# A change to a kernel

A Trainium2 kernel in raw Bass. Each change is traced through the code before it is run; then its result is given, and at the end why.

## The inputs

From the reference program:

~~~python
kernel_name = 'mk_audio_tower_d2_tok_audfeat1024_r4_430b46'
~~~

The reference program's inputs, by name, type and shape:

~~~text
x: float32 [4, 128, 750]
L0_tok_W: float32 [256, 128]
L0_tok_b: float32 [256]
L0_attn_Wq: float32 [256, 256]
L0_attn_Wk: float32 [256, 256]
L0_attn_Wv: float32 [256, 256]
L0_ffn_wq: float32 [256, 256]
L0_ffn_wk: float32 [256, 256]
L0_ffn_wv: float32 [256, 256]
L0_ffn_wo: float32 [256, 256]
L0_ffn_w1: float32 [256, 1024]
L0_ffn_w2: float32 [1024, 256]
L0_ffn_w3: float32 [256, 1024]
L0_ffn_attn_norm_w: float32 [256]
L0_ffn_ff_norm_w: float32 [256]
L0_ffn_moe_norm_w: float32 [256]
L0_ffn_router_w: float32 [256, 8]
L0_ffn_ew1: float32 [8, 256, 256]
L0_ffn_ew2: float32 [8, 256, 256]
L0_ffn_ew3: float32 [8, 256, 256]
L1_attn_Wqkv: float32 [256, 768]
L1_attn_Wout: float32 [256, 256]
L1_ffn_w1: float32 [1024, 256]
L1_ffn_b1: float32 [1024]
L1_ffn_w2: float32 [256, 1024]
L1_ffn_b2: float32 [256]
~~~

## The kernel

This version passes the check below. Parts that the changes do not touch are left out, as marked.

~~~python
from contextlib import ExitStack
import concourse.bass as bass
from concourse import mybir
import numpy as np
F32 = mybir.dt.float32
F32R = mybir.dt.float32r
BF16 = mybir.dt.bfloat16
U32 = mybir.dt.uint32
I32 = mybir.dt.int32
ACT = mybir.ActivationFunctionType
ALU = mybir.AluOpType
AX_X = mybir.AxisListType.X
P = 128
B, C_IN, T = 4, 128, 750
D, KC = 256, 2
TT, NT = 125, 6
NTILES = B * NT
# ... lines 18 to 25 left out
        self.shared, self.name, self.per, self.used = shared, name, per, False
    @property
    def sem(self):
        self.used = True
        return self.shared.get(self.name)
    def at(self, i, k=None):
        return i * self.per + (self.per if k is None else k) + self.shared.left.get(self.name, FIRST)
class SharedSemaphores:
    def __init__(self, nc, stack):
        self.nc, self.stack, self.held, self.left, self.started = nc, stack, {}, {}, set()
    def get(self, name):
        if name not in self.held:
            self.held[name] = self.stack.enter_context(self.nc.semaphore(name))
        return self.held[name]
    def start(self, pool, counts):
        for c in counts.values():
            if c.name not in self.started:
                self.started.add(c.name)
                pool.sem_inc(self.get(c.name), FIRST)
# ... lines 45 to 48 left out
class Memory:
    def __init__(self, nc, stack, keep=None):
        self.nc, self.stack, self.keep = nc, stack, keep.keep if keep else stack
        self.shared = keep.shared if keep else SharedSemaphores(nc, stack)
    def sb(self, name, shape, dt):
        return self.stack.enter_context(self.nc.sbuf_tensor(name, shape, dt))
    def ps(self, name, shape):
        return self.stack.enter_context(self.nc.psum_tensor(name, shape, F32))
    def sem(self, name):
# ... lines 58 to 69 stand in the diff
    return [(t0 + (t1 - t0) * (i + 0.5) / len(steps), s) for i, s in enumerate(steps)]
class Trips:
# ... lines 72 to 81 left out
        self.before, n_before = order(1)
# ... lines 83 to 85 left out
        self.after, n_after = order(-1)
# ... lines 87 to 101 left out
def count_at(c, name, t, which, k=None):
# ... lines 103 to 105 left out
    return t * NT + (which * NT + i)
def split3(eng, out, lhs, rhs, first=True, last=True):
# ... lines 108 to 114 stand in the diff
        w_raw = m.sb("a_w_raw", [P, 3, KC, D], F32)
        wt_raw = m.sb("a_wt_raw", [P, KC, P], F32)
# ... lines 117 to 132 left out
        half = m.sb("a_half", [TT, NT], F32)
# ... lines 134 to 144 left out
        rden = m.sb("a_rden", [TT, NT], F32)
        probs = m.sb("a_probs", [TT, 2, T], F32)
# ... lines 147 to 165 stand in the diff
        steps += over(QK_AT - NT, QK_BY - NT, [("qk", (n, ec, s)) for n in range(2) for s in range(2) for ec in range(KC)])
        steps += [(QK_BY - NT, ("rotate", ()))] + over(CUT_AT - NT, CUT_BY - NT, [("cut", (s, n)) for s in range(2) for n in range(2)])
# ... lines 168 to 176 left out
        def at(name, t, which, k=None):
# ... lines 178 to 185 left out
        def flat(bank):
# ... lines 187 to 193 stand in the diff
            sp.dma_start(wt_raw[:], io["L0_tok_W"].rearrange("(c p) d -> p c d", p=P)).then_inc(load, 16)
            sp.dma_start(x_sb[:], io["x"].rearrange("b c t -> c b t")).then_inc(load, 16)
            for n, name in enumerate(("L0_attn_Wq", "L0_attn_Wk")):
                sp.dma_start(w_raw[:, n], io[name].rearrange("(p c) d -> p c d", c=KC)).then_inc(load, 16)
            sp.dma_start(w_raw[:, 2], io["L0_attn_Wv"].rearrange("(c p) d -> p c d", p=P)).then_inc(load, 16)
            for k in range(2):
                sp.dma_start(bias[:, k], io["L0_tok_b"].rearrange("(a d) -> a d", a=1).to_broadcast([TT, D]))\
                  .then_inc(load, 16)
            sp.dma_start(cos[:], io["cos_one"]).then_inc(load, 16)
            sp.dma_start(sin[:], io["sin_one"]).then_inc(load, 16)
            sp.dma_start(mask[:], io["mask_next"]).then_inc(load, 16)
            sp.dma_start(half[:], io["minus_half"]).then_inc(load, 16)
            sp.wait_ge(zeroed, 1)
            sp.wait_ge(load, loads)
            sp.dma_start(scratch["slots"][E_N * REGION:].rearrange("(j p) d -> p j d", p=P),
                         zeros[:].unsqueeze(1).to_broadcast([P, SPARE_TILES, D])).then_inc(cleared, 16)
        @block.tensor
        def _(pe):
            pe.wait_ge(load, loads)
            for ec in range(KC):
                mm = pe.transpose(ps[:, 0, ec * P:(ec + 1) * P], wt_raw[:, ec, :], ident[:])
            mm.then_inc(set_wT, 1)
            pe.wait_ge(set_scale, 1)
            for n in range(3):
# ... lines 218 to 221 left out
                mm.then_inc(set_wT, 1)
            pe.wait_ge(set_lo, 3)
# ... lines 224 to 227 left out
            def step(t, kind, which, args, p):
# ... lines 229 to 236 left out
                elif kind == "uT":
                    t0, t1 = UT[args[0]]
                    pe.wait_ge(c["u"].sem, at("u", t, which, t1))
# ... lines 240 to 301 left out
        def _(act):
# ... lines 303 to 306 left out
            def step(t, kind, which, args, p):
                bank = bank_of(t, p)
                if kind == "uT":
                    t0, t1 = UT[args[0]]
# ... lines 311 to 344 left out
        def _(pool):
            keep.shared.start(pool, c)
            pool.memset(decay[:], 0.9).then_inc(set_const, 1)
            pool.memset(zeros[:], 0.0).then_inc(zeroed, 1)
            pool.wait_ge(load, loads)
            pool.tensor_scalar(w_raw[:, 0], w_raw[:, 0], float(D) ** -0.5, None, ALU.mult).then_inc(set_scale, 1)
            def step(t, kind, which, args, p):
                if kind == "norm":
                    pool.wait_ge(c["ve"].sem, at("ve", t, which))
                    pool.tensor_tensor(rstd[:], rstd[:], half[:], ALU.pow).then_inc(c["rstd"].sem, 1)
                elif kind == "rotate":
                    for n in range(2):
                        pool.wait_ge(c["rope_mul"].sem, at("rope_mul", t, which, 8 * n + 8))
                        if n == 0:
                            pool.wait_ge(c["qk_lo"].sem, at("qk_lo", t, which, 0))
                        pool.tensor_tensor(rot[:, n, 0], prod[:, 0], prod[:, 1], ALU.subtract)\
                            .then_inc(c["rope_sum"].sem, 1)
                        pool.tensor_tensor(rot[:, n, 1], prod[:, 2], prod[:, 3], ALU.add)\
                            .then_inc(c["rope_sum"].sem, 1)
            trips.run(pool, step)
        @block.vector
        def _(dve):
            dve.wait_ge(set_wT, 1)
            dve.tensor_scalar(tok_wT[:], ps[:, 0, 0:D], 0.5, None, ALU.mult)
            for n in range(3):
                dve.wait_ge(set_hi, n + 1)
                dve.tensor_tensor(w_lo[:, n].rearrange("p k e -> p (k e)"), ps[:, 1 + n, :],
                                  w_hi[:, n].bitcast(F32).rearrange("p k e -> p (k e)"), ALU.subtract)\
                   .then_inc(set_lo, 1)
            dve.wait_ge(set_const, 1)
            def step(t, kind, which, args, p):
# ... lines 376 to 378 left out
                if kind == "ema":
                    rows = x_sb[:, t + which, :]
                    dve.tensor_scalar(xs[:], rows, 0.1, None, ALU.mult).then_inc(c["xs"].sem, 1)
# ... lines 382 to 408 left out
                elif kind == "uT":
                    (g,) = args
                    t0, t1 = UT[g]
# ... lines 412 to 463 left out
                    dve.sem_inc(free_sem(t, p), 1)
# ... lines 465 to 470 stand in the diff
SLOTS = ((0, 0), (0, 1), (1, 0), (1, 1), (0, 2), (2, 0))
STACK = len(SLOTS) * HD
ROWS = STACK + 3
E_N = 8
SLOT_TILES = (2 * B * T + E_N * P) // P
REGION = (T * B + 2 * P) // P * P
# ... lines 477 to 483 stand in the diff
        w_hi = m.sb(f"{L}_w_hi", [P, 3, KC, D], F32R)
        w_lo = m.sb(f"{L}_w_lo", [P, 3, KC, D], F32R)
        wo = m.sb(f"{L}_wo", [P, KC, D], F32)
        mask_w = 2 * TT + 2 if local else TT
        mask_q = m.sb(f"{L}_mask_q", [TT, mask_w], BF16)
        mask_k = m.sb(f"{L}_mask_k", [TT, mask_w], BF16)
        half = m.sb(f"{L}_half", [TT, NT], F32)
# ... lines 491 to 500 left out
        k_st = m.sb(f"{L}_k_st", [ROWS, H, T], BF16)
        v_ext = m.sb(f"{L}_v_ext", [TT, NT, H, 2 * HD], F32)
# ... lines 503 to 514 left out
        ps = m.ps(f"{L}_ps", [P, 8, BANK])
# ... lines 516 to 593 left out
        load = m.sem(f"{L}_load")
        set_w = m.sem(f"{L}_set_w")
        set_hi = m.sem(f"{L}_set_hi")
        set_const = m.sem(f"{L}_set_const")
# ... lines 598 to 602 left out
        UT = ((0, 2), (2, 4), (4, 6))
# ... lines 604 to 660 left out
        def at(name, t, which, k=None):
# ... lines 662 to 672 left out
        with ExitStack() as inner:
# ... lines 674 to 680 stand in the diff
                for n in range(3):
                    src = io["L1_attn_Wqkv"][:, n * D:(n + 1) * D] if local else io[names[n]]
                    sp.dma_start(raw[:, n], src.rearrange("(k p) e -> p k e", p=P)).then_inc(load, 16)
                src = io["L1_attn_Wout" if local else "L0_ffn_wo"]
                sp.dma_start(wo[:], src.rearrange("(k p) e -> p k e", p=P)).then_inc(load, 16)
                sp.dma_start(mask_q[:], io["mask_window_q" if local else "mask_causal_q"]).then_inc(load, 16)
                sp.dma_start(mask_k[:], io["mask_window_k" if local else "mask_causal_k"]).then_inc(load, 16)
                sp.dma_start(half[:], io["minus_half"]).then_inc(load, 16)
                if local:
                    sp.dma_start(cos[:], io["cos_heads"]).then_inc(load, 16)
                    sp.dma_start(sin[:], io["sin_heads"]).then_inc(load, 16)
                else:
                    sp.dma_start(r_raw[:], io["L0_ffn_router_w"].rearrange("(k p) e -> p k e", p=P)).then_inc(load, 16)
                    sp.dma_start(iota[:], io["expert_iota"]).then_inc(load, 16)
                    sp.dma_start(tiles[:], io["tile_iota"]).then_inc(load, 16)
                    sp.dma_start(before[:], io["before_me"]).then_inc(load, 16)
                    sp.dma_start(row_no[:], io["row_no"]).then_inc(load, 16)
                    sp.dma_start(norm_w[:], io["L0_ffn_attn_norm_w"].rearrange("(a d) -> a d", a=1)
                                 .to_broadcast([TT, D])).then_inc(load, 16)
                sp.wait_ge(load, n_loads)
            @block.scalar
            def _(act):
                for n in range(3):
                    act.wait_ge(set_w, n + 1)
                    act.activation(w_hi[:, n], rawp[:, n], ACT.Copy).then_inc(set_hi, 1)
                if not local:
                    act.wait_ge(load, n_loads)
                    act.activation(r_hi[:], r_raw[:], ACT.Copy).then_inc(set_hi, 1)
            @block.vector
            def _(dve):
                dve.wait_ge(load, n_loads)
                for n in range(3):
                    for k in range(KC):
                        src, dst = raw[:, n, k], rawp[:, n, k]
                        if n < 2:
                            src = src.rearrange("p (h d) -> p d h", d=HD)
                            dst = dst.rearrange("p (d h) -> p d h", d=HD)
                        mm = dve.tensor_scalar(dst, src, float(HD) ** -0.5 if n == 0 else 1.0, None, ALU.mult)
                    mm.then_inc(set_w, 1)
                for n in range(3):
                    dve.wait_ge(set_hi, n + 1)
                    dve.tensor_tensor(w_lo[:, n], rawp[:, n], w_hi[:, n].bitcast(F32), ALU.subtract)
                if not local:
# ... lines 724 to 738 stand in the diff
                if not (isinstance(t, int) and t == -1):
                    sp.wait_ge(c["sec_mm"].sem, at("sec_mm", t, 0, (g + 1) * N_SEC))
                for n, dst in enumerate((q_st, k_st)):
                    sp.dma_start(dst[0:STACK, g * HG:(g + 1) * HG], scratch["stacks"][n, :, g * HG:(g + 1) * HG])\
                      .then_inc(c[f"stacked{g}"].sem, 16)
            def step(t, kind, which, args, p):
                if kind == "cut":
# ... lines 746 to 749 left out
                    for k in range(3):
                        full = (n + 1) * (SPLITS if k == 0 else 1)
                        sp.wait_ge(c[f"part{k}"].sem, at(f"part{k}", t, which, full))
                        for row, slot in enumerate(SLOTS):
                            if slot[n] == k:
                                rows = scratch["stacks"][n, row * HD:(row + 1) * HD].rearrange("d h t -> (d h) t")
# ... lines 756 to 774 left out
        def _(pe):
# ... lines 776 to 779 left out
            def step(t, kind, which, args, p):
                if kind == "uT":
                    t0, t1 = UT[args[0]]
                    pe.wait_ge(c["u"].sem, at("u", t, which, t1))
# ... lines 784 to 840 left out
                elif kind == "turn":
                    g, k = args
                    t0, t1 = ((0, 4), (4, 6))[k]
# ... lines 844 to 926 left out
        def _(act):
            def step(t, kind, which, args, p):
                bank = bank_of(t, p)
                if kind == "uT":
                    k = args[0]
                    t0, t1 = UT[k]
# ... lines 933 to 1007 left out
        @block.gpsimd
        def _(pool):
            keep.shared.start(pool, c)
            def step(t, kind, which, args, p):
# ... lines 1012 to 1024 stand in the diff
                        pool.wait_ge(c["rope_mul"].sem, at("rope_mul", t, which, 8 * n + 8))
# ... lines 1026 to 1034 left out
                elif kind == "place":
                    pool.wait_ge(c["slots"].sem, at("slots", t, which, 1))
                    pool.tensor_tensor(pool_waiter[:], half[:, 0:1], half[:, 0:1], ALU.add)
# ... lines 1038 to 1048 left out
                elif kind == "rms":
                    pool.wait_ge(c["rms_ve"].sem, at("rms_ve", t, which))
                    pool.tensor_tensor(rms[:], rms[:], half[:], ALU.pow).then_inc(c["rms"].sem, 1)
# ... lines 1052 to 1055 left out
        def _(dve):
            links = [0]
            def link(ins):
                links[0] += 1
                ins.then_inc(tabling, 1)
                dve.wait_ge(tabling, links[0])
            def step(t, kind, which, args, p):
# ... lines 1063 to 1083 left out
                elif kind == "uT":
                    k = args[0]
                    t0, t1 = UT[k]
# ... lines 1087 to 1184 left out
                    dve.tensor_copy(slot_now[:], slot_f[:]).then_inc(c["slots"].sem, 1)
# ... lines 1186 to 1246 left out
                elif kind == "turn":
                    g, k = args
                    t0, t1 = ((0, 4), (4, 6))[k]
# ... lines 1250 to 1259 left out
                elif kind == "back":
                    (i,) = args
                    rows = ps[:TT, bank, :].rearrange("p (h w) -> p h w", w=2 * HD)
                    dve.reciprocal(rden[:, i], rows[:, :, HD]).then_inc(c["rden"].sem, 1)
# ... lines 1264 to 1308 left out
E_H = 256
FF = 1024
CT = 4
CN = CT * TT
NCH = B * T // CN
SL = FF // E_H
WF = 3 * KC * E_H
W_UP = 2 * KC * E_H
PRE = 2
# ... lines 1318 to 1337 stand in the diff
        hd = [m.sb(f"c_hd{k}", [P, 2, KC, CN], F32R) for k in range(2)]
# ... lines 1339 to 1352 stand in the diff
        with ExitStack() as inner:
            d = Memory(nc, inner, keep)
            dw_hi = d.sb("c_dw_hi", [P, SL, WF], F32R)
            dw_lo = d.sb("c_dw_lo", [P, SL, WF], F32R)
            ew_hi = d.sb("c_ew_hi", [P, E_N * WF], F32R)
            ew_lo = d.sb("c_ew_lo", [P, E_N * WF], F32R)
        with ExitStack() as inner:
            d = Memory(nc, inner, keep)
            d.sb("c_pad0", [P, SL, WF], F32)
            dw_raw = d.sb("c_dw_raw", [P, SL, WF], F32)
            d.sb("c_pad1", [P, E_N, WF], F32)
            ew_raw = d.sb("c_ew_raw", [P, E_N, WF], F32)
        with ExitStack() as inner:
            d = Memory(nc, inner, keep)
            d.sb("c_pad2", [P, 2 * SL, WF], F32)
# ... lines 1368 to 1374 stand in the diff
        gT = [[buf[:, 1, k * D:(k + 1) * D] for buf in (g_hi, g_lo)] for k in range(2)]
        def weight(e, lo, a, b):
            if e < SL:
                return (dw_lo if lo else dw_hi)[:, e, a:b]
            return (ew_lo if lo else ew_hi)[:, (e - SL) * WF + a:(e - SL) * WF + b]
        def raw(e, a, b):
            return dw_raw[:, e, a:b] if e < SL else ew_raw[:, e - SL, a:b]
        def outputs_before(j):
            return 16 * (j // 4)
        def made_after(n):
            ahead = [2 + (SL + E_N - 2) * k // (PRE_UNITS - 1) for k in range(PRE_UNITS)]
# ... lines 1386 to 1392 stand in the diff
                up = raw(e, 0, W_UP).rearrange("p (c k n) -> p c k n", c=KC, k=2)
                for k, name in enumerate(("1", "3")):
                    src = io[f"L0_ffn_w{name}"][:, e * E_H:(e + 1) * E_H] if e < SL else io[f"L0_ffn_ew{name}"][e - SL]
                    sp.dma_start(up[:, :, k], src.rearrange("(c p) n -> p c n", p=P)).then_inc(w_in[e], 16)
                src = io["L0_ffn_w2"][e * E_H:(e + 1) * E_H] if e < SL else io["L0_ffn_ew2"][e - SL]
                sp.dma_start(raw(e, W_UP, WF).rearrange("p (c n) -> p c n", c=KC),
                             src.rearrange("(c p) n -> p c n", p=P)).then_inc(w_in[e], 16)
            def hd_rows(c):
                if c >= 2:
                    sp.wait_ge(s["up_mm"], 2 * SL * (c - 1))
                for k in range(2):
                    sp.dma_start(hd[c % 2][:, k].bitcast(F32), scratch["hdT"][k, :, :, c * CN:(c + 1) * CN])\
                      .then_inc(hd_in[c % 2], 16)
# ... lines 1406 to 1414 stand in the diff
            weights(0)
            hd_rows(0)
            for e in range(1, SL):
                weights(e)
            sp.dma_start(half[:], io["minus_half"]).then_inc(s["const_in"], 16)
            sp.dma_start(ff_w[:], io["L0_ffn_ff_norm_w"].rearrange("(a d) -> a d", a=1).to_broadcast([TT, D]))\
              .then_inc(s["const_in"], 16)
            hd_rows(1)
# ... lines 1423 to 1435 stand in the diff
            for c in range(4, NCH):
                hd_rows(c)
        @block.tensor
        def _(pe):
            def head(n):
                c, e = n // SL, n % SL
                if c == 0:
                    pe.wait_ge(s["made_lo"], 2 * e + 1)
                if e == 0:
                    pe.wait_ge(hd_in[c % 2], 32 * (c // 2 + 1))
                for hc in range(2):
                    if n == PRE_UNITS:
                        pe.wait_ge(s["s_mul"] if hc else s["xlo"], SLOT_TILES)
# ... lines 1449 to 1456 left out
            def tail(n):
# ... lines 1458 to 1461 left out
                if e == 0 and c == PRE:
                    pe.wait_ge(s["ocp"], SLOT_TILES)
                if e == 0 and c >= 2:
                    pe.wait_ge(s["h_upd"], CT * (c - 1))
                for i in range(CT):
                    out = ps[:TT, 4 + 2 * (c % 2) + i // 2, (i % 2) * D:(i % 2 + 1) * D]
                    for hc in range(2):
# ... lines 1469 to 1471 left out
                        closes = e == SL - 1 and hc == 1
                        pe.matmul(out, hi, w_hi, start=opens, stop=False, skip_group_check=True)
                        pe.matmul(out, hi, w_lo, start=False, stop=False, skip_group_check=True)
# ... lines 1475 to 1487 stand in the diff
                offset[j] = pe.value_load(where[0:1, 0, j:j + 1], min_val=0, max_val=(E_N - 1) * WF)
# ... lines 1489 to 1491 left out
                for kc in range(KC):
                    mm = split3(pe, ps[:, 2 + j % 2, :], [x[:, kc * P:(kc + 1) * P] for x in xT[j % 2]],
                                [w[:, bass.ds(offset[j] + kc * 2 * E_H, 2 * E_H)] for w in (ew_hi, ew_lo)],
# ... lines 1495 to 1520 left out
            pe.wait_ge(s["made_lo"], 2 * (SL + E_N))
# ... lines 1522 to 1539 left out
        def _(act):
            def make(e):
                act.wait_ge(w_in[e], 48)
                for a, b in ((0, W_UP), (W_UP, WF)):
                    act.activation(weight(e, 0, a, b), raw(e, a, b), ACT.Copy).then_inc(s["made_hi"], 1)
            def unit(n):
                for hc in range(2):
                    act.wait_ge(s["up_mm"], 2 * n + hc + 1)
                    if n == PRE_UNITS:
                        act.wait_ge(s["t2"], SLOT_TILES)
                        act.wait_ge(o_out[2 + hc], stores_of(2 + hc))
# ... lines 1551 to 1553 left out
                for hc in range(2):
                    act.wait_ge(s["gated"], 2 * n + hc + 1)
                    if n == PRE_UNITS:
                        act.wait_ge(s["D_mm"], SLOT_TILES)
# ... lines 1558 to 1560 left out
            def squares(c):
                act.wait_ge(s["down_mm"], SL * (c + 1))
                for i in range(CT):
                    if c or i:
                        act.wait_ge(s["sq"], CT * c + i)
                    if c >= 2 and i == 0:
                        act.wait_ge(s["ve"], c - 1)
# ... lines 1568 to 1578 stand in the diff
                if j == 0:
                    act.wait_ge(s["g_lo"], 2 * PRE_UNITS)
# ... lines 1581 to 1583 left out
            def out_copy(j):
                act.wait_ge(s["D_mm"], j + 1)
                if j >= 4:
                    act.wait_ge(o_out[j % 4], outputs_before(j))
# ... lines 1588 to 1593 left out
            def x_high(j):
                act.wait_ge(s["t1"], j + 1)
                if j == 0:
                    act.wait_ge(s["down_mm"], PRE_UNITS)
# ... lines 1598 to 1622 left out
            for n in range(PRE_UNITS, UNITS):
# ... lines 1624 to 1626 left out
                if n in MOE_AT:
                    moe_squares(MOE_AT[n])
            squares(NCH - 1)
        @block.gpsimd
        def _(pool):
            def root(c):
                pool.wait_ge(s["ve"], c + 1)
# ... lines 1634 to 1640 stand in the diff
            for k in range(4):
# ... lines 1642 to 1654 stand in the diff
                    moe_root(MOE_AT[n])
# ... lines 1656 to 1667 stand in the diff
                touched[tile] = add_to_h.done = add_to_h.done + 1
                dve.tensor_tensor(h[:, tile, :], h[:, tile, :], src, ALU.add).then_inc(s["h_upd"], 1)
# ... lines 1670 to 1684 left out
            def variance(c):
                dve.wait_ge(s["sq"], CT * (c + 1))
                dve.tensor_scalar(rms[:, c % 2], ss[:, c % 2], 1.0 / D, LN_EPS, ALU.mult, ALU.add)\
# ... lines 1688 to 1693 stand in the diff
                       .then_inc(s["scaled"], 1)
                for i in range(CT):
                    out = ps[:TT, 4 + 2 * (c % 2) + i // 2, (i % 2) * D:(i % 2 + 1) * D]
# ... lines 1697 to 1711 stand in the diff
                return scaled_done[c]
# ... lines 1713 to 1721 stand in the diff
            def x_low(j):
# ... lines 1723 to 1728 left out
            def g_low(j):
# ... lines 1730 to 1736 stand in the diff
                unit(n)
                if n % SL == 2 and n > SL:
                    variance(n // SL - 1)
                for e in made_after(n):
                    make(e)
                if n % SL == 2 and n > SL:
                    finish(n // SL - 1)
# ... lines 1744 to 1767 left out
            dve.wait_ge(s["h_upd"], 2 * NTILES)
# ... lines 1769 to 1771 left out
def stage_quantised(nc, keep, io, h, ident):
    with ExitStack() as stack:
# ... lines 1774 to 1782 left out
        half = m.sb("e_half", [TT, NT], F32)
# ... lines 1784 to 1799 left out
        ps = m.ps("e_ps", [P, 8, BANK])
# ... lines 1801 to 1803 left out
        peaked, topped, scaled = m.sem("e_peaked"), m.sem("e_topped"), m.sem("e_scaled")
# ... lines 1805 to 1807 left out
        up_mm, gelu, hid_peak = m.sem("e_up_mm"), m.sem("e_gelu"), m.sem("e_hid_peak")
# ... lines 1809 to 1815 stand in the diff
            sp.dma_start(w2, io["L1_ffn_w2"].rearrange("(c p) f -> p c f", p=P)).then_inc(loaded, 16)
            sp.dma_start(b1[:], io["L1_ffn_b1"].rearrange("(p c) -> p c", c=FC)).then_inc(loaded, 16)
            sp.dma_start(b2[:], io["L1_ffn_b2"].rearrange("(a d) -> a d", a=1).to_broadcast([TT, D])).then_inc(loaded, 16)
            sp.dma_start(half[:], io["minus_half"]).then_inc(loaded, 16)
        @block.gpsimd
        def _(pool):
# ... lines 1822 to 1828 left out
            for b in range(B):
# ... lines 1830 to 1833 left out
                pool.tensor_tensor(rstd[:, cols], rstd[:, cols], half[:], ALU.pow).then_inc(rstd_ok, 1)
# ... lines 1835 to 1842 left out
            for c2 in range(NCH // 2):
                rows = h[:, c2 * 2 * CT:(c2 + 1) * 2 * CT, :]
# ... lines 1845 to 1847 left out
        def _(act):
            for k, w in ((W1, w1), (W2, w2)):
                act.wait_ge(scaled, k + 1)
                act.activation(w, w, ACT.Copy, scale=inv[:, k:k + 1], bias=ROUND).then_inc(w_shift, 1)
            for n in range(8):
                act.wait_ge(w_turned, n + 1)
                src = ps[:, n % 4, :].rearrange("p (c q) -> p c q", q=P)
                dst = w1T[:, n // 2, 4 * (n % 2):4 * (n % 2) + 4, :] if n < 4 else \
                    w2T[:, 2 * (n - 4):2 * (n - 4) + 2, :].rearrange("p c (k q) -> p (c k) q", q=P)
                act.activation(dst, src, ACT.Copy).then_inc(w_ready, 1)
            act.wait_ge(scaled, U + 1)
            for c in range(NCH):
                rows = u[:, c * CT:(c + 1) * CT, :]
                act.activation(rows, rows, ACT.Copy, scale=inv[:TT, U:U + 1], bias=ROUND).then_inc(u_shift, 1)
            act.wait_ge(biased, 1)
            with act.Fori(0, NCH) as c:
                for k in range(FC):
                    act.wait_ge(up_mm, c * FC + k + 1)
                    act.activation(hid[:, k, bass.ds(c * CN, CN)], ps[:, k, 0:CN], ACT.Gelu,
                                   scale=out_scale[:, 0:1], bias=b1s[:, k:k + 1]).then_inc(gelu, 1)
            act.wait_ge(scaled, HID + 1)
            with act.Fori(0, NCH) as c:
                rows = hid[:, :, bass.ds(c * CN, CN)]
                act.activation(rows, rows, ACT.Copy, scale=inv[:, HID:HID + 1], bias=ROUND).then_inc(q_shift, 1)
        @block.tensor
        def _(pe):
# ... lines 1874 to 1914 left out
        def _(dve):
            chain = m.sem("e_chain")
            links = [0]
            def link(ins):
                links[0] += 1
                ins.then_inc(chain, 1)
                dve.wait_ge(chain, links[0])
            def scale_of(k):
# ... lines 1923 to 1925 left out
                dve.reciprocal(inv[:, col], scale[:, col]).then_inc(scaled, 1)
# ... lines 1927 to 1953 left out
            dve.wait_ge(scaled, 3)
# ... lines 1955 to 1960 left out
            for c in range(NCH):
                dve.wait_ge(u_shift, c + 1)
                rows = u[:, c * CT:(c + 1) * CT, :]
                dve.tensor_scalar(rows, rows, -ROUND, None, ALU.add).then_inc(u_int, 1)
# ... lines 1965 to 1975 left out
            dve.wait_ge(scaled, 4)
# ... lines 1977 to 1997 left out
            dve.wait_ge(added, ADDED_FIRST + NTILES)
def audio_tower(nc, io, out):
    with ExitStack() as stack:
        keep = Memory(nc, stack)
        h = keep.sb("h", [TT, NTILES, D], F32)
        ident = keep.sb("ident", [P, P], F32)
# ... lines 2004 to 2010 stand in the diff
                    pool.memset(t[:], 0.0).then_inc(ready, 1)
                    pool.wait_ge(ready, 2 * k + 1)
                    pool.affine_select(out=t[:], in_=t[:], compare_op=ALU.not_equal, fill=1.0, base=0,
                                       pattern=[[-1, P]], channel_multiplier=1).then_inc(ready, 1)
                pool.wait_ge(ready, 4)
        chosen = keep.sb("chosen", [TT, NTILES, 2], F32)
        slot = keep.sb("slot", [TT, 2, NTILES], U32)
        where = keep.sb("where", [1, 2, SLOT_TILES], I32)
        routing = {"chosen": chosen, "slot": slot, "where": where, "sent": keep.sem("sent")}
        scratch = {"hdT": nc.dram_tensor("scratch_hdT", (2, P, KC, B * T), F32, kind="Internal").ap(),
                   "slots": nc.dram_tensor("scratch_slots", (SLOT_ROWS, D), F32, kind="Internal").ap(),
# ... lines 2022 to 2033 stand in the diff
                  .then_inc(stored, 16)
                sp.wait_ge(stored, 16)
# ... lines 2036 to 2069 left out
    arrays, io = {}, {}
# ... lines 2071 to 2073 left out
        io[name] = nc.dram_tensor(f"in_{name}_dram", a.shape, _mybir.dt.from_np(a.dtype), kind="ExternalInput").ap()
# ... lines 2075 to 2079 left out
~~~

## The check

Each version is built for the chip and then run in the instruction-level simulator with its race detector on. The run must end, and the outputs must be finite and agree with the reference within bounds. A version can fail by a data race, a semaphore race, a deadlock, NaN or inf, wrong values, a read of memory that it has not written, or a refusal by the build. The simulator fills memory that was never written with NaN and refuses most reads of bytes that still belong to an earlier tile.

## Change 1, to the kernel above

~~~diff
--- before.py
+++ after.py
@@ -58,12 +58,6 @@
         return self.keep.enter_context(self.nc.semaphore(name))
     def stage_sem(self, name):
         return self.stack.enter_context(self.nc.semaphore(name))
-    def give_back(self, sems):
-        with self.nc.Block() as block:
-            @block.gpsimd
-            def _(pool):
-                for sem in sems:
-                    pool.sem_clear(sem)
     def counts(self, **per):
         return {k: Count(self.shared, k, n) for k, n in per.items()}
 def over(t0, t1, steps):
@@ -108,7 +102,7 @@
     eng.matmul(out, lhs[0], rhs[0], start=first, stop=False)
     eng.matmul(out, lhs[0], rhs[1], start=False, stop=False)
     return eng.matmul(out, lhs[1], rhs[0], start=False, stop=last)
-def stage_tok_attn(nc, keep, io, h, ident, identb, scratch, cleared):
+def stage_tok_attn(nc, keep, sems, io, h, ident, identb, scratch, cleared):
     with ExitStack() as stack:
         m = Memory(nc, stack, keep)
         x_sb = m.sb("a_x", [P, B, T], F32)
@@ -147,19 +141,19 @@
         pT_hi = m.sb("a_pT_hi", [TT, 2, NT, TT], F32R)
         pT_lo = m.sb("a_pT_lo", [TT, 2, NT, TT], F32R)
         zeros = m.sb("a_zeros", [P, D], F32)
-        zeroed = m.sem("a_zeroed")
+        zeroed = Memory(nc, sems, keep).stage_sem("a_zeroed")
         ps = m.ps("a_ps", [P, 8, BANK])
         HALF = T // 2 + T // 2 % 2
         HALVES = ((0, HALF), (HALF, T))
         UT = ((0, 2), (2, 4), (4, 5), (5, 6))
         EMA_AT, TOK_AT, NORM_AT, UT_AT, QK_AT, QK_BY, CUT_AT, CUT_BY = 0.268, 0.4, 1.196, 1.4, 1.9, 5.116, 5.003, 5.6
         TURN_AT, WEIGH_AT, V_BY = 1.367, 2.091, 1.8
-        load = m.sem("a_load")
-        set_wT = m.sem("a_set_wT")
-        set_hi = m.sem("a_set_hi")
-        set_lo = m.sem("a_set_lo")
-        set_scale = m.sem("a_set_scale")
-        set_const = m.sem("a_set_const")
+        load = Memory(nc, sems, keep).stage_sem("a_load")
+        set_wT = Memory(nc, sems, keep).stage_sem("a_set_wT")
+        set_hi = Memory(nc, sems, keep).stage_sem("a_set_hi")
+        set_lo = Memory(nc, sems, keep).stage_sem("a_set_lo")
+        set_scale = Memory(nc, sems, keep).stage_sem("a_set_scale")
+        set_const = Memory(nc, sems, keep).stage_sem("a_set_const")
         steps = [(EMA_AT - NT, ("ema", ())), (NORM_AT - NT, ("norm", ()))]
         steps += over(TOK_AT - NT, NORM_AT - NT - 0.01, [("tok", (g,)) for g in range(3)])
         steps += over(UT_AT - NT, QK_AT - NT, [("uT", (g,)) for g in range(len(UT))])
@@ -187,7 +181,7 @@
             return ps[:, bank:bank + 2, :].rearrange("p b n -> p (b n)")
         def width(i):
             return min(T, (i + 2) * TT)
-        block = stack.enter_context(nc.Block())
+        block = stack.enter_context(nc.Block(no_gpsimd_drain=True))
         loads = 16 * 11
         @block.sync
         def _(sp):
@@ -465,6 +459,7 @@
             trips.run(dve, step)
             dve.wait_ge(c["h_upd"].sem, c["h_upd"].at(B - 1))
         keep.shared.close(c)
+        return [zeroed, load, set_wT, set_hi, set_lo, set_scale, set_const]
 H, HD = 16, 16
 HG = 4
 GROUPS = H // HG
@@ -477,7 +472,7 @@
 SPARE_TILES = SLOT_TILES - -(-2 * B * T // P)
 SLOT_ROWS = E_N * REGION + SPARE_TILES * P
 WINDOW = 128
-def stage_heads(nc, keep, io, h, ident, identb, local, routing=None, scratch=None):
+def stage_heads(nc, keep, io, h, ident, identb, local, routing=None, scratch=None, used=()):
     L = "d" if local else "b"
     with ExitStack() as stack:
         m = Memory(nc, stack, keep)
@@ -674,7 +669,7 @@
             raw = pv_sb[:].rearrange("p g t -> p (g t)")[:, 0:3 * KC * D].rearrange("p (n k e) -> p n k e", n=3, k=KC)
             rawp = o_full[:].rearrange("p (n k) e -> p n k e", k=KC)
             names = ("L0_ffn_wq", "L0_ffn_wk", "L0_ffn_wv")
-            block = inner.enter_context(nc.Block())
+            block = inner.enter_context(nc.Block(no_gpsimd_drain=True))
             n_loads = 16 * (9 if local else 13)
             @block.sync
             def _(sp):
@@ -724,15 +719,22 @@
                     dve.wait_ge(set_hi, 4)
                     dve.tensor_tensor(r_lo[:], r_raw[:], r_hi[:].bitcast(F32), ALU.subtract)
                     dve.tensor_scalar(filled[:], iota[:], float(REGION), None, ALU.mult)
-            if not local:
-                @block.gpsimd
-                def _(pool):
+            @block.gpsimd
+            def _(pool):
+                pool.memset(k_st[STACK:ROWS], 1.0).then_inc(set_const, 1)
+                pool.wait_ge(set_const, 1)
+                pool.memset(v_ext[:, :, :, HD:2 * HD], 0.0).then_inc(set_const, 1)
+                pool.wait_ge(set_const, 2)
+                pool.memset(v_ext[:, :, :, HD:HD + 1], 1.0).then_inc(set_const, 1)
+                for sem in used:
+                    pool.sem_clear(sem)
+                if not local:
                     pool.memset(ones[:], 1.0)
                     pool.memset(within[:, :, 1:], 1.0)
                     pool.memset(within[:, :, 0:1], 0.0)
                     pool.memset(ones_e[:], 1.0)
                     pool.memset(zero_rows[:], 0.0)
-        block = stack.enter_context(nc.Block())
+        block = stack.enter_context(nc.Block(no_gpsimd_drain=True))
         @block.sync
         def _(sp):
             def load_group(t, g):
@@ -1012,13 +1014,6 @@
                 if kind == "norm":
                     pool.wait_ge(c["ve"].sem, at("ve", t, which))
                     pool.tensor_tensor(rstd[:], rstd[:], half[:], ALU.pow).then_inc(c["rstd"].sem, 1)
-                    if isinstance(t, int) and t == -1:
-                        pool.memset(v_ext[:, :, :, HD:2 * HD], 0.0).then_inc(set_const, 1)
-                        pool.wait_ge(set_const, 1)
-                        pool.memset(v_ext[:, :, :, HD:HD + 1], 1.0).then_inc(set_const, 1)
-                        pool.wait_ge(set_const, 2)
-                        pool.memset(k_st[STACK:ROWS], 1.0).then_inc(set_const, 1)
-                        pool.wait_ge(set_const, 3)
                 elif kind == "cut":
                     (n,) = args
                     if local:
@@ -1318,20 +1313,23 @@
 T_BANK, D_BANK = (4, 6) if PRE % 2 == 0 else (6, 4)
 UNITS = NCH * SL
 PRE_UNITS = PRE * SL
-GATHERS = 6
-MOE_AT = {12: 0, 14: 1, 16: 2, 17: 3, 19: 4, 21: 5}
-def stage_ffn(nc, keep, io, h, ident, routing, scratch, cleared):
+GATHERS = 12
+GT = NTILES // GATHERS
+GOT = 4
+GATHER_AT = {8: range(0, 3), **{n: range(n - 6, n - 5) for n in range(9, 18)}}
+MOE_AT = {n: n - 10 for n in range(10, 22)}
+XB = 6
+def stage_ffn(nc, keep, sems, io, h, ident, routing, scratch, cleared):
     names = ("const_in made_hi made_lo moe_in up_mm down_mm silu gated g_hi "
              "g_lo sq ve rms_ok h_upd t1 xhi xlo U_mm s_silu s_mul t2 ghi glo D_mm ocp mixed m_sq m_ve m_rms "
-             "scaled linked").split()
-    with ExitStack() as stack:
-        m = Memory(nc, stack, keep)
-        s = {n: m.stage_sem(f"c_{n}") for n in names}
-        for n, many in (("w_in", SL + E_N), ("hd_in", 2), ("x_in", 4), ("o_out", 4)):
-            s[n] = [m.stage_sem(f"c_{n}{k}") for k in range(many)]
-        s["got"] = [m.sem(f"c_got{k}") for k in range(GATHERS)]
-        ffn_program(nc, keep, io, h, ident, routing, scratch, cleared, s)
-        m.give_back([s[n] for n in names] + s["w_in"] + s["hd_in"] + s["x_in"] + s["o_out"])
+             "scaled m_scaled").split()
+    m = Memory(nc, sems, keep)
+    s = {n: m.stage_sem(f"c_{n}") for n in names}
+    for n, many in (("w_in", SL + E_N), ("hd_in", 2), ("x_in", XB), ("o_out", 4)):
+        s[n] = [m.stage_sem(f"c_{n}{k}") for k in range(many)]
+    s["got"] = [keep.sem(f"c_got{k}") for k in range(GOT)]
+    ffn_program(nc, keep, io, h, ident, routing, scratch, cleared, s)
+    return [s[n] for n in names] + s["w_in"] + s["hd_in"] + s["x_in"] + s["o_out"]
 def ffn_program(nc, keep, io, h, ident, routing, scratch, cleared, s):
     with ExitStack() as stack:
         m = Memory(nc, stack, keep)
@@ -1339,14 +1337,14 @@
         ag = m.sb("c_ag", [P, 2, BANK], F32)
         g_hi = m.sb("c_g_hi", [P, 2, BANK], F32R)
         g_lo = m.sb("c_g_lo", [P, 2, BANK], F32R)
-        xrows = m.sb("c_xrows", [P, 4, D], F32)
+        xrows = m.sb("c_xrows", [P, XB, D], F32)
         obufs = m.sb("c_obufs", [P, 2, D], F32)
         ff_w = m.sb("c_ff_w", [TT, D], F32)
         junk = m.sb("c_junk", [TT, D], F32)
         ss = m.sb("c_ss", [TT, 2, CT], F32)
         rms = m.sb("c_rms", [TT, 2, CT], F32)
-        ss_m = m.sb("c_ss_m", [TT, GATHERS, CT], F32)
-        rms_m = m.sb("c_rms_m", [TT, GATHERS, CT], F32)
+        ss_m = m.sb("c_ss_m", [TT, GATHERS, GT], F32)
+        rms_m = m.sb("c_rms_m", [TT, GATHERS, GT], F32)
         half = m.sb("c_half", [TT, NT], F32)
         ps = m.ps("c_ps", [P, 8, BANK])
         chosen, slot, where = (routing[k] for k in ("chosen", "slot", "where"))
@@ -1368,7 +1366,7 @@
             rows = [d.sb(f"c_rows{k}", [TT, NTILES, D], F32) for k in range(2)]
             moe_w = d.sb("c_moe_w", [TT, D], F32)
         w_in, hd_in, x_in, o_out, got = (s[n] for n in ("w_in", "hd_in", "x_in", "o_out", "got"))
-        xrow = [xrows[:, k] for k in range(4)]
+        xrow = [xrows[:, k] for k in range(XB)]
         obuf = [obufs[:, 0], obufs[:, 1], ag[:, 0, D:2 * D], ag[:, 1, D:2 * D]]
         sg = [ag[:, k, 0:D] for k in range(2)]
         xT = [[buf[:, 0, k * D:(k + 1) * D] for buf in (g_hi, g_lo)] for k in range(2)]
@@ -1386,7 +1384,7 @@
             return range(ahead[n], ahead[n + 1]) if n + 1 < PRE_UNITS else ()
         def stores_of(k):
             return 16 * len(range(k, SLOT_TILES, 4))
-        block = stack.enter_context(nc.Block())
+        block = stack.enter_context(nc.Block(no_gpsimd_drain=True))
         @block.sync
         def _(sp):
             def weights(e):
@@ -1406,9 +1404,9 @@
             def row_of(j):
                 return sp.value_load(where[0:1, 1, j:j + 1], min_val=0, max_val=SLOT_ROWS - P)
             def x_rows(j):
-                if j >= 4:
-                    sp.wait_ge(s["t1"], j - 3)
-                sp.dma_start(xrow[j % 4], scratch["slots"][bass.ds(row_of(j), P)]).then_inc(x_in[j % 4], 16)
+                if j >= XB:
+                    sp.wait_ge(s["t1"], j - XB + 1)
+                sp.dma_start(xrow[j % XB], scratch["slots"][bass.ds(row_of(j), P)]).then_inc(x_in[j % XB], 16)
             def out_rows(j):
                 sp.wait_ge(s["ocp"], j + 1)
                 sp.dma_start(scratch["slot_out"][j * P:(j + 1) * P], obuf[j % 4]).then_inc(o_out[j % 4], 16)
@@ -1423,13 +1421,13 @@
             for e in range(SL, SL + E_N):
                 weights(e)
             sp.wait_ge(cleared, 16)
-            for j in range(4):
+            for j in range(XB):
                 x_rows(j)
             hd_rows(2)
             hd_rows(3)
             for j in range(SLOT_TILES):
-                if j + 4 < SLOT_TILES:
-                    x_rows(j + 4)
+                if j + XB < SLOT_TILES:
+                    x_rows(j + XB)
                 out_rows(j)
             sp.dma_start(moe_w[:], io["L0_ffn_moe_norm_w"].rearrange("(a d) -> a d", a=1).to_broadcast([TT, D]))\
               .then_inc(s["moe_in"], 16)
@@ -1475,13 +1473,13 @@
                         mm = pe.matmul(out, lo, w_hi, start=False, stop=closes, skip_group_check=True)
                 mm.then_inc(s["down_mm"], 1)
             def T1(j):
-                pe.wait_ge(x_in[j % 4], 16 * (j // 4 + 1))
+                pe.wait_ge(x_in[j % XB], 16 * (j // XB + 1))
                 if j == 0:
                     pe.wait_ge(s["gated"], 2 * PRE_UNITS)
                 if j >= 2:
                     pe.wait_ge(s["xlo"], j - 1)
                 for kc in range(KC):
-                    mm = pe.transpose(ps[:, j % 2, kc * P:(kc + 1) * P], xrow[j % 4][:, kc * P:(kc + 1) * P], ident[:])
+                    mm = pe.transpose(ps[:, j % 2, kc * P:(kc + 1) * P], xrow[j % XB][:, kc * P:(kc + 1) * P], ident[:])
                 mm.then_inc(s["t1"], 1)
             offset = {}
             def U(j):
@@ -1568,11 +1566,11 @@
                     act.activation(junk[:], ps[:TT, 4 + 2 * (c % 2) + i // 2, (i % 2) * D:(i % 2 + 1) * D], ACT.Square,
                                    accum_out=ss[:, c % 2, i:i + 1]).then_inc(s["sq"], 1)
             def moe_squares(g):
-                for i in range(CT):
-                    act.wait_ge(s["mixed"], 2 * (g * CT + i + 1))
+                for i in range(GT):
+                    act.wait_ge(s["mixed"], 2 * (g * GT + i + 1))
                     if g or i:
-                        act.wait_ge(s["m_sq"], g * CT + i)
-                    act.activation(rows[0][:, g * CT + i], rows[1][:, g * CT + i], ACT.Square,
+                        act.wait_ge(s["m_sq"], g * GT + i)
+                    act.activation(rows[0][:, g * GT + i], rows[1][:, g * GT + i], ACT.Square,
                                    accum_out=ss_m[:, g, i:i + 1]).then_inc(s["m_sq"], 1)
             def silu(j):
                 act.wait_ge(s["U_mm"], j + 1)
@@ -1634,7 +1632,7 @@
                 pool.tensor_tensor(rms[:, c % 2], rms[:, c % 2], half[:, 0:CT], ALU.pow).then_inc(s["rms_ok"], 1)
             def moe_root(g):
                 pool.wait_ge(s["m_ve"], g + 1)
-                pool.tensor_tensor(rms_m[:, g], rms_m[:, g], half[:, 0:CT], ALU.pow).then_inc(s["m_rms"], 1)
+                pool.tensor_tensor(rms_m[:, g], rms_m[:, g], half[:, 0:GT], ALU.pow).then_inc(s["m_rms"], 1)
             pool.wait_ge(s["const_in"], 32)
             for c in range(PRE):
                 root(c)
@@ -1642,13 +1640,12 @@
                 pool.wait_ge(o_out[k], stores_of(k))
             pool.wait_ge(s["D_mm"], SLOT_TILES)
             for n in range(PRE_UNITS, UNITS):
-                if n < PRE_UNITS + GATHERS:
-                    g = n - PRE_UNITS
-                    for i in range(g * CT, (g + 1) * CT):
+                for g in GATHER_AT.get(n, ()):
+                    for i in range(g * GT, (g + 1) * GT):
                         for k in range(2):
                             pool.indirect_dma_start(rows[k][:, i], None, scratch["slot_out"],
                                                     bass.IndirectOffsetOnAxis(ap=slot[:, k, i:i + 1], axis=0))\
-                                .then_inc(got[g], 16)
+                                .then_inc(got[g % GOT], 16)
                 if n % SL == 2 and n > PRE_UNITS + SL:
                     root(n // SL - 1)
                 if n in MOE_AT:
@@ -1656,12 +1653,7 @@
             root(NCH - 1)
         @block.vector
         def _(dve):
-            links = [0]
             touched = {}
-            def link(ins):
-                links[0] += 1
-                ins.then_inc(s["linked"], 1)
-                dve.wait_ge(s["linked"], links[0])
             def add_to_h(tile, src):
                 if tile in touched:
                     dve.wait_ge(s["h_upd"], touched[tile])
@@ -1688,6 +1680,8 @@
                    .then_inc(s["ve"], 1)
             def finish(c):
                 dve.wait_ge(s["rms_ok"], c + 1)
+                if c == 0:
+                    dve.wait_ge(s["const_in"], 32)
                 for i in range(CT):
                     out = ps[:TT, 4 + 2 * (c % 2) + i // 2, (i % 2) * D:(i % 2 + 1) * D]
                     dve.scalar_tensor_tensor(out, out, rms[:, c % 2, i:i + 1], ff_w[:], ALU.mult, ALU.mult)\
@@ -1697,15 +1691,15 @@
                     dve.wait_ge(s["scaled"], scaled_base(c) + i + 1)
                     add_to_h(c * CT + i, out)
             def mix(g):
-                dve.wait_ge(got[g], 16 * 2 * CT)
-                for i in range(g * CT, (g + 1) * CT):
+                dve.wait_ge(got[g % GOT], 16 * 2 * GT * (g // GOT + 1))
+                for i in range(g * GT, (g + 1) * GT):
                     dve.tensor_scalar(rows[0][:, i], rows[0][:, i], chosen[:, i, 0:1], None, ALU.mult)\
                        .then_inc(s["mixed"], 1)
                     dve.wait_ge(s["mixed"], 2 * i + 1)
                     dve.scalar_tensor_tensor(rows[1][:, i], rows[1][:, i], chosen[:, i, 1:2], rows[0][:, i],
                                              ALU.mult, ALU.add).then_inc(s["mixed"], 1)
             def moe_variance(g):
-                dve.wait_ge(s["m_sq"], CT * (g + 1))
+                dve.wait_ge(s["m_sq"], GT * (g + 1))
                 dve.tensor_scalar(rms_m[:, g], ss_m[:, g], 1.0 / D, LN_EPS, ALU.mult, ALU.add).then_inc(s["m_ve"], 1)
             scaled_done = {}
             def scaled_base(c):
@@ -1713,9 +1707,11 @@
             def moe_finish(g):
                 dve.wait_ge(s["m_rms"], g + 1)
                 dve.wait_ge(s["moe_in"], 16)
-                for i in range(g * CT, (g + 1) * CT):
-                    link(dve.scalar_tensor_tensor(rows[1][:, i], rows[1][:, i], rms_m[:, g, i % CT:i % CT + 1], moe_w[:],
-                                                  ALU.mult, ALU.mult))
+                for i in range(g * GT, (g + 1) * GT):
+                    dve.scalar_tensor_tensor(rows[1][:, i], rows[1][:, i], rms_m[:, g, i % GT:i % GT + 1], moe_w[:],
+                                             ALU.mult, ALU.mult).then_inc(s["m_scaled"], 1)
+                for i in range(g * GT, (g + 1) * GT):
+                    dve.wait_ge(s["m_scaled"], i + 1)
                     add_to_h(i, rows[1][:, i])
             for c in range(NCH):
                 scaled_done[c] = CT * c
@@ -1730,7 +1726,6 @@
                 dve.wait_ge(s["ghi"], j + 1)
                 dve.tensor_tensor(gT[j % 2][1], ps[:, T_BANK + j % 2, 0:D], gT[j % 2][0].bitcast(F32), ALU.subtract)\
                    .then_inc(s["glo"], 1)
-            dve.wait_ge(s["const_in"], 32)
             make(0)
             make(1)
             for n in range(PRE_UNITS):
@@ -1809,7 +1804,7 @@
         q_shift, q_ready, down_mm, added, biased = (m.sem(f"e_{n}") for n in
                                                     ("q_shift", "q_ready", "down_mm", "added", "biased"))
         W1, W2, U, HID = range(4)
-        block = stack.enter_context(nc.Block())
+        block = stack.enter_context(nc.Block(no_gpsimd_drain=True))
         @block.sync
         def _(sp):
             sp.dma_start(w1, io["L1_ffn_w1"].rearrange("(p c) d -> p c d", c=FC)).then_inc(loaded, 16)
@@ -2004,7 +1999,7 @@
         identb = keep.sb("identb", [P, P], BF16)
         ready = keep.sem("const_ready")
         stored = keep.sem("stored")
-        with nc.Block() as block:
+        with nc.Block(no_gpsimd_drain=True) as block:
             @block.gpsimd
             def _(pool):
                 for k, t in enumerate((ident, identb)):
@@ -2022,12 +2017,14 @@
                    "slot_out": nc.dram_tensor("scratch_slot_out", (SLOT_TILES * P, D), F32, kind="Internal").ap()}
         scratch["stacks"] = nc.dram_tensor("scratch_stacks", (2, STACK, H, T), BF16, kind="Internal").ap()
         cleared = keep.sem("cleared")
-        stage_tok_attn(nc, keep, io, h, ident, identb, scratch, cleared)
-        stage_heads(nc, keep, io, h, ident, identb, False, routing, scratch)
-        stage_ffn(nc, keep, io, h, ident, routing, scratch, cleared)
-        stage_heads(nc, keep, io, h, ident, identb, True, None, scratch)
+        with ExitStack() as sems:
+            used = stage_tok_attn(nc, keep, sems, io, h, ident, identb, scratch, cleared)
+            stage_heads(nc, keep, io, h, ident, identb, False, routing, scratch, used)
+        with ExitStack() as sems:
+            used = stage_ffn(nc, keep, sems, io, h, ident, routing, scratch, cleared)
+            stage_heads(nc, keep, io, h, ident, identb, True, None, scratch, used)
         stage_quantised(nc, keep, io, h, ident)
-        with nc.Block() as block:
+        with nc.Block(no_gpsimd_drain=True) as block:
             @block.sync
             def _(sp):
                 sp.dma_start(out.rearrange("b (i p) d -> p (b i) d", p=TT), h[:].rearrange("p (b i) d -> p (b i) d", b=B))\
~~~

### Trace

1. Hunks in order.
- `give_back` and its clearing block go.
- `stage_tok_attn` takes `sems`. Seven semaphores (`a_zeroed`, `a_load`, five `a_set_*`) move to that stack and are returned.
- Blocks get `no_gpsimd_drain=True`.
- `stage_heads` takes `used`. Its setup block now has pool memset `k_st` and `v_ext` and clear `used`; the old memsets in step "norm" go.
- `stage_ffn`: GATHERS 6 to 12, GT = 2, GOT = 4 semaphores, new `GATHER_AT` and `MOE_AT`, `xrows` with XB = 6 slots, `ss_m`/`rms_m` reshaped, `linked` replaced by `m_scaled`.
- The `const_in` wait on dve moves into `finish(0)`.
- The tower nests the stages in two `sems` stacks.

2. Semaphore lifetime. Are the seven clears ordered after the last waits on them? Those waits are in stage a's block, and the clears are in a later block. The first `sems` stack closes only after `stage_heads(... False ...)`, so a later stage can take the numbers only after they are cleared. The ffn list is cleared in the setup block of `stage_heads(... True ...)`, again a block later. DMA increments to ffn semaphores are consumed before that: `w_in` by act at 48, `hd_in` by head, `x_in` by T1, `o_out` by pool with `stores_of(k)`, `moe_in` by dve, `const_in` by pool at 32. `got` comes from `keep.sem` and is never cleared, and is used by one stage only. The clears hold, given a barrier at block ends.

3. Semaphore number. The ffn list is 31 names plus 12 + 2 + 6 + 4 = 55, now held through stage d. The Trainium skill gives 256 per core. The full count needs left-out lines, so no total can be formed; seven a-semaphores and two `got` are saved.

4. Setup memsets. `k_st[STACK:ROWS]` is partitions 96 to 98. `v_ext` zeros then ones overlap in column HD; `pool.wait_ge(set_const, 2)` orders them. The third increment has no wait in the setup block, and `ones`, `within`, `zero_rows` carry none either. Their readers are in the next block. Does the block end still order them without the gpsimd drain? The skill says a sequencer increment is not completion while a drain is. What the option leaves in the barrier is not printed. This remains an open risk, not a finding. The memset targets are not the `pv_sb` and `o_full` regions used as staging.

5. `xrows`. SLOT_TILES = (6000 + 1024) // 128 = 54. First loads j = 0..5 go to slots 0..5 without a wait. j = 6: `wait_ge(t1, 1)`, meaning T1(0) has read slot 0. j = 53: slot 5, wait t1 >= 48, so T1(47), the last user of slot 5, is done. T1(6) waits x_in[0] >= 32; T1(53) waits x_in[5] >= 144, nine loads. The increments for slot j start only after t1 passed the previous T1 on that slot, which itself waited for its load. Each value has one source. Circular wait? The sp loop does `x_rows(j + 6)`, needing T1(j), before `out_rows(j)`; T1(j) needs only x_in and xlo(j-2), which is looser than the former distance of 4. Growth is 2 KiB per partition; no total can be formed from the printed lines.

6. Small pieces. `half[:, 0:GT]` is [125, 2], matching `rms_m[:, g]`. `moe_squares` waits mixed >= 2(2g + i + 1): g = 0 gives 2 and 4, g = 11 gives 46 and 48; 24 tiles give 48 increments. `moe_variance` waits m_sq >= 2(g + 1), at most 24. `moe_finish`: `m_scaled` reaches i + 1 for tile i, with increments in dve order, and the add reads after that wait. The scalar index i % 2 is right as g * 2 is even.

7. `const_in`. dve reads `ff_w` first in `finish(0)`, which waits 32 before the loop. `make` reads weights under other waits as far as printed. Closed by `if c == 0: dve.wait_ge(s["const_in"], 32)`.

8. Gathers. Pool trips: n = 8 issues g = 0, 1, 2 on got[0], got[1], got[2]; n = 9 issues g = 3 on got[3]; n = 10 issues g = 4 on got[0]; n = 17 issues g = 11 on got[3]. Each g is 2 tiles × 2 DMAs = 4 DMAs = 64 increments. `mix(0)` waits got[0] >= 64, `mix(4)` waits 128, `mix(8)` waits 192. Totals agree: 3 × 64 = 192.

9. Must gather 0 have landed before gather 4 is issued? Pool's waits between them: before the loop, `const_in`, roots, `o_out`, `D_mm`. In trip 8: gathers only; `n % SL == 2` is false and 8 is not in MOE_AT. Trip 9: the same. Trip 10: the `for g in GATHER_AT.get(n, ())` loop comes first and issues gather 4; `root` is skipped, since 10 > 12 is false; `moe_root(0)` comes after. So pool issues gathers 0, 1, 2, 3, 4 with no wait in between. Sixteen engines each raise got[0] by one per DMA, for gather 0 and gather 4 alike.

10. Can the wait at 64 be met by gather 4? The skill says nothing orders the 16 engines against each other, and warns that two in-flight DMAs sharing a semaphore let the later one's early engines fill the count. If one engine runs ahead to gather 4 while another still owes a gather 0 increment, 64 is reached with part of `rows[k][:, 0:2]` not landed. `mix(0)` then reads those rows against the DMA write. Before, each of the six gathers had its own `got[g]`, so 128 was the whole total and only its own DMAs could meet it.

11. Middle trip. n = 11 issues gather 5 on got[1], after `moe_root(0)` has waited m_ve >= 1. That proves mix(0), not mix(1). Whether dve placed mix(1) before `moe_variance(0)` is in left-out lines. For gather 4 no dve ordering matters, as no pool wait exists at all. The order is one trip short: gather g + 4 is in trip g + 10, ahead of `moe_root(g)` in that same trip.

12. Memory side of the gathers: each tile has its own place in `rows`, and pool passed `D_mm` at 54 and all `o_out` before the first, so weights and `slot_out` are settled.

13. Weighing. The shared `got[0]` between gathers 0 and 4 is certain in structure on every schedule: the increments are unordered with the wait at 64. The open risks are the skipped gpsimd drain after the setup memsets and the semaphore number, both resting on unseen behaviour. A checker that treats one software queue as completing in order would let the gathers through, which leaves some chance of a pass. The forecast is a semaphore race at `dve.wait_ge(got[g % GOT], ...)`.

Verdict before the run: it fails with a semaphore race (chance of passing: 36 in 100).

### Result

The version failed with a semaphore race.

~~~text
SemaphoreRace: DVE (I-17808) waits for semaphore $246 c_got0 >= 64, which can be met by Pool (I-17140) (incremented it to 16), Pool (I-17143) (incremented it to 32), Pool (I-17146) (incremented it to 48), Pool (I-17149) (incremented it to 64) and also by Pool (I-17188) (incremented it to 80), Pool (I-17191) (incremented it to 96), Pool (I-17194) (incremented it to 112), Pool (I-17197) (incremented it to 128): on hardware the wait may pass after either.
~~~

## Trying a fix

Steps 9 to 11 found it: I-17808 is `mix(0)` waiting for `c_got0` >= 64. I-17140 to I-17149 are gather 0; I-17188 to I-17197, reaching 128, are gather 4. `GATHER_AT` must issue gather g + 4 after `moe_root(g)`, without needing more semaphores.

~~~diff
--- before.py
+++ after.py
@@ -1317,5 +1317,5 @@
 GT = NTILES // GATHERS
 GOT = 4
-GATHER_AT = {8: range(0, 3), **{n: range(n - 6, n - 5) for n in range(9, 18)}}
+GATHER_AT = {8: range(0, 3), 9: range(3, 4), **{n: range(n - 7, n - 6) for n in range(11, 19)}}
 MOE_AT = {n: n - 10 for n in range(10, 22)}
 XB = 6
~~~

Gather g + 4 now follows `moe_root(g)`. Its `m_ve` wait needs `m_sq`, then `mixed`, hence the passed `got` wait of `mix(g)`. Gathers 4 to 11 use trips 11 to 18, ahead of their roots in trips 14 to 21; counts stay 64, 128, 192. A left-out early `mix` could deadlock, though that is unlikely. Semaphores and space do not grow. The omitted gpsimd drain and a fault hidden behind this one remain the main risks. Chance of passing: 82 in 100.

The patched version passed the check.

The run confirms that no race on `got` is left and that no deadlock came up in the simulator; the patched version was not run on a chip. The patch cures the fault, with somewhat more order than needed, since the passed wait of `mix(g)` would do. "`GATHER_AT` must issue" is too strong: a Pool wait on `mixed` ahead of gather g + 4 could order it too. That form was not run. In trip 14 it would stand before `root`, and whether dve reaches the needed `mix` without that root rests on left-out lines. Given up is one trip of lead for gathers 4 to 11.

## Why change 1 failed

For a wait for at least a count, an uncounted increment is safe when it is ordered after the wait or after the increments that the wait counted. Gather 4's were ordered after neither. The Trainium skill on DMA supplies the reason: engines finish independently, so two DMAs in flight on one semaphore can pass a wait early. Before the change, a separate `got[g]` protected each gather. A chip could read rows of gather 0 that have not landed (not run).

The trace in hindsight. Steps 9 and 10 decided the case and hold: no Pool wait stood between gather 0 and gather 4, and that left the wait at 64 open. Step 11 placed the fault rightly, one trip short. The doubts of steps 3 and 4, about the semaphore number and about `no_gpsimd_drain=True` after the setup memsets, rested on left-out lines or unseen builder behaviour. The patched version keeps the option and the four `got` semaphores; its pass settles both doubts for the check only. Step 11's order of `mix(1)` also rested on left-out lines, but the patched version does not depend on it: gather 5 now follows `moe_root(1)`. Step 5 was wrong in two details, neither of which bears on the race. The sp loop's wait is not looser than before: `x_rows(j + 4)` formerly waited for t1 >= j + 1, and `x_rows(j + 6)` waits for the same count. T1(0) also waits for `gated`, and what else PE must do before T1(j) is in left-out lines.

To carry over. When a change makes several DMA batches share a rotating set of semaphores, find, for each reuse, what orders the later batch's issue after the earlier batch's consumer has passed its wait, or after every increment which that wait counts. Either is enough, but the wait on the issuing queue that proves it must stand before the reuse rather than later in the same trip.
